# A change to a kernel

A Trainium2 kernel in raw Bass. Each change is traced through the code before it is run; then its result is given, and at the end why.

## The inputs

From the reference program:

~~~python
kernel_name = 'mk_sandwich_d4_jaxref_r4_51ba25'
~~~

The reference program's inputs, by name, type and shape:

~~~text
L0_attn_x: float32 [4, 1024, 256]
L0_attn_w_q: float32 [256, 256]
L0_attn_w_k: float32 [256, 256]
L0_attn_w_v: float32 [256, 256]
L0_attn_w_o: float32 [256, 256]
L0_ffn_W: float32 [256, 256]
L0_ffn_b: float32 [256]
L0_ffn_lora_down: float32 [4, 100]
L0_ffn_lora_up: float32 [50, 4]
L0_ffn_down_aux: float32 [100, 256]
L0_ffn_up_aux: float32 [256, 50]
L1_attn_Wq: float32 [256, 256]
L1_attn_bq: float32 [256]
L1_attn_Wk: float32 [256, 32]
L1_attn_bk: float32 [32]
L1_attn_Wv: float32 [256, 32]
L1_attn_bv: float32 [32]
L1_attn_Wo: float32 [256, 256]
L1_attn_bo: float32 [256]
L1_ffn_gate_w: float32 [256, 16]
L1_ffn_gate_b: float32 [16]
L1_ffn_shared_wg: float32 [256, 128]
L1_ffn_shared_wu: float32 [256, 128]
L1_ffn_shared_wd: float32 [128, 256]
L1_ffn_experts_wg: float32 [16, 256, 128]
L1_ffn_experts_wu: float32 [16, 256, 128]
L1_ffn_experts_wd: float32 [16, 128, 256]
L2_attn_in_proj_w: float32 [1024, 256]
L2_attn_conv_w: float32 [512, 1, 4]
L2_attn_conv_b: float32 [512]
L2_attn_x_proj_w: float32 [96, 512]
L2_attn_dt_proj_w: float32 [512, 64]
L2_attn_dt_proj_b: float32 [512]
L2_attn_A_log: float32 [512, 16]
L2_attn_D: float32 [512]
L2_attn_out_proj_w: float32 [256, 512]
L2_ffn_w1_w: float32 [1024, 256]
L2_ffn_w1_s: float32 [1024]
L2_ffn_w2_w: float32 [1024, 256]
L2_ffn_w2_s: float32 [1024]
L2_ffn_h1_w: float32 [1024, 1024]
L2_ffn_h1_s: float32 [1024]
L2_ffn_h2_w: float32 [1024, 1024]
L2_ffn_h2_s: float32 [1024]
L2_ffn_w3_w: float32 [256, 1024]
L2_ffn_w3_s: float32 [256]
L3_attn_Wq: float32 [256, 256]
L3_attn_Wk: float32 [256, 256]
L3_attn_Wv: float32 [256, 256]
L3_attn_Wo: float32 [256, 256]
L3_attn_rel_emb: float32 [32, 16]
L3_ffn_W1: float32 [1024, 256]
L3_ffn_b1: float32 [1024]
L3_ffn_W2: float32 [256, 1024]
L3_ffn_b2: float32 [256]
~~~

## The kernel

This version passes the check below. Parts that the changes do not touch are left out, as marked.

~~~python
from contextlib import ExitStack
import numpy as np
import concourse.bass as bass
from concourse import mybir
F32 = mybir.dt.float32
BF16 = mybir.dt.bfloat16
I32 = mybir.dt.int32
U32 = mybir.dt.uint32
ALU = mybir.AluOpType
ACT = mybir.ActivationFunctionType
AX = mybir.AxisListType.X
P = 128
BATCH, SEQ, D = 4, 1024, 256
TOKENS = BATCH * SEQ
TILES = TOKENS // P
KC = D // P
BT = 4
TB = BT * P
NB = TILES // BT
SEQ_TILES = SEQ // P
HEADS, HD = 16, 16
SPLIT = 6
STACK = SPLIT * HD
LN_EPS = 1e-5
def wait(eng, sem, value):
    if not isinstance(value, int) or value > 0:
        eng.wait_ge(sem, value)
# ... lines 28 to 39 left out
        self.ident = ctx.enter_context(nc.sbuf_tensor("ident", [P, P], F32))
        self.identb = ctx.enter_context(nc.sbuf_tensor("identb", [P, P], BF16))
# ... lines 42 to 44 left out
        self.psum = ctx.enter_context(nc.psum_tensor("banks", [P, 8, 512], F32))
class Scope:
    def __init__(self, nc, ctx, name):
        self.nc, self.ctx, self.name, self.sems = nc, ctx, name, []
        ctx.callback(self.release)
    def sb(self, name, shape, dt=F32):
        return self.ctx.enter_context(self.nc.sbuf_tensor(f"{self.name}_{name}", shape, dt))
    def sem(self, name):
        self.sems.append(self.nc.alloc_semaphore(f"{self.name}_{name}"))
        return self.sems[-1]
    def release(self):
        for sem in self.sems:
# ... lines 57 to 60 left out
        self.chip, self.nc = chip, chip.nc
# ... lines 62 to 87 left out
    def __init__(self, chip, s, source=None):
        self.chip, self.nc, self.source = chip, chip.nc, source
        self.rows = s.sb("pre_rows", [P, BT, D])
# ... lines 91 to 93 left out
        self.turned = s.sem("turned")
# ... lines 95 to 121 left out
    def __init__(self, chip, s, bank, source=None):
        self.chip, self.nc = chip, chip.nc
# ... lines 124 to 126 left out
        self.rows = s.sb("post_rows", [P, BT, D])
# ... lines 128 to 142 left out
        loaded, cleared = s.sem("loaded"), s.sem("cleared")
        block = ctx.enter_context(nc.Block())
        @block.sync
        def _(sp):
            sp.dma_start(chip.x[:], x_in.rearrange("(t p) d -> p t d", p=P)).then_inc(loaded, 16)
            sp.wait_ge(loaded, 16)
        @block.gpsimd
        def _(g):
            for t, fill in ((chip.ident, 0.0), (chip.identb, 0.0), (chip.ones, 1.0),
                            (chip.eps, LN_EPS), (chip.mhalf, -0.5)):
                nc.gpsimd.memset(t[:], fill)
            g.drain()
            for t in (chip.ident, chip.identb):
                nc.gpsimd.affine_select(out=t[:], in_=t[:], compare_op=ALU.not_equal, fill=1.0,
                                        base=0, pattern=[[-1, P]], channel_multiplier=1)
# ... lines 158 to 161 left out
        stored = s.sem("stored")
        block = ctx.enter_context(nc.Block())
        @block.sync
        def _(sp):
            sp.dma_start(x_out.rearrange("(t p) d -> p t d", p=P), chip.x[:]).then_inc(stored, 16)
            sp.wait_ge(stored, 16)
def projection(chip, name, weight, bias=None, source=None, lora=None):
# ... lines 169 to 174 left out
        loaded, weight_ready = s.sem("loaded"), s.sem("weight_ready")
# ... lines 176 to 185 left out
        block = ctx.enter_context(nc.Block())
        @block.sync
        def _(sp):
            sp.dma_start(w[:], weight.rearrange("(c p) n -> p c n", p=P)).then_inc(loaded, 16)
            if bias is not None:
                sp.dma_start(b[:], bias).then_inc(loaded, 16)
            if lora:
                for t, a in ((ld, down_t), (la, down_aux), (lu, up_t), (lx, up_aux_t)):
                    sp.dma_start(t[:], a).then_inc(loaded, 16)
# ... lines 195 to 234 left out
            def step(n, parity):
                if not (isinstance(n, int) and n == NB - 1):
                    pre.vector(v, n + 1)
                wait(v, projected, n + 1)
                post.vector(v, n)
            paired(v, NB, step)
        @block.gpsimd
        def _(g):
            pre.gpsimd(g, 0)
            def step(n, parity):
                if not (isinstance(n, int) and n == NB - 1):
                    pre.gpsimd(g, n + 1)
                post.gpsimd(g, n)
            paired(g, NB, step)
        @block.scalar
        def _(act):
            pre.scalar(act, 0, 0, projected, 0)
            pre.scalar(act, 1, 1, projected, 0)
            def step(n, parity):
                if not (isinstance(n, int) and n >= NB - 2):
                    pre.scalar(act, n + 2, parity, projected, n + 1)
            paired(act, NB, step)
class Parts:
# ... lines 258 to 260 left out
        self.parts = s.sb(name + "_parts", [P, 3, width], BF16)
    def vector(self, v, value, p=P):
        nc, rest, parts = self.nc, self.rest, self.parts
# ... lines 264 to 270 left out
def attention_inputs(chip, name, wq, wk, wv, scratch, v_sb, rope=None, scale=1.0):
    nc = chip.nc
    with ExitStack() as ctx:
# ... lines 274 to 277 left out
        loaded = s.sem("loaded")
# ... lines 279 to 282 left out
        stored = [s.sem("q_stored"), s.sem("k_stored")]
# ... lines 284 to 287 left out
        banks = [chip.psum[:, 2:4, :], chip.psum[:, 4:6, :]]
        v_bank = chip.psum[:, 6:8, :].rearrange("p b (k d) -> p (b k) d", d=D)
        block = ctx.enter_context(nc.Block())
        @block.sync
        def _(sp):
# ... lines 293 to 297 left out
            def step(n, parity):
                for j in range(2):
                    wait(sp, cut[j], n + 1)
                    for part in range(3):
                        rows = scratch[j, part, :, bass.ds(n * TB, TB)]
                        for c in range(KC):
                            to = rows.rearrange("(h c e) t -> c h e t", c=KC, e=HD // KC)[c] if rope else \
                                rows[c * P:(c + 1) * P, :]
                            sp.dma_start(to, qk[j].parts[:, part, c * TB:(c + 1) * TB]).then_inc(stored[j], 16)
            paired(sp, NB, step)
            for j in range(2):
                sp.wait_ge(stored[j], 96 * NB)
# ... lines 310 to 333 left out
        def _(act):
            pre.scalar(act, 0, 0, v_done, 0)
            pre.scalar(act, 1, 1, v_done, 0)
            def step(n, parity):
                wait(act, v_done, n + 1)
                nc.scalar.copy(v_sb[:, bass.ds(n * BT, BT), :, 0:HD],
                               v_bank.rearrange("p k (h d) -> p k h d", d=HD)).then_inc(v_used, 1)
                if not (isinstance(n, int) and n >= NB - 2):
                    pre.scalar(act, n + 2, parity, v_done, n + 1)
            paired(act, NB, step)
        @block.gpsimd
        def _(g):
            nc.gpsimd.memset(v_sb[:, :, :, HD:HD + 1], 1.0)
            pre.gpsimd(g, 0)
            def step(n, parity):
                if not (isinstance(n, int) and n == NB - 1):
                    pre.gpsimd(g, n + 1)
            paired(g, NB, step)
        @block.vector
        def _(v):
# ... lines 354 to 356 left out
            def step(n, parity):
                if not (isinstance(n, int) and n == NB - 1):
                    pre.vector(v, n + 1)
                for j, done in ((0, q_done), (1, k_done)):
# ... lines 361 to 373 left out
                    else:
                        nc.vector.tensor_scalar(turned_qk[:], banks[j], scale if j == 0 else 1.0, None,
                                                ALU.mult).then_inc(used[j], 1)
                        v.drain()
                    wait(v, stored[j], n * 96)
                    qk[j].vector(v, turned_qk[:].rearrange("p c t -> p (c t)")).then_inc(cut[j], 1)
            paired(v, NB, step)
def attention_core(chip, name, scratch, v_sb, y, scale, bias=None):
    nc = chip.nc
# ... lines 383 to 417 stand in the diff
            base = (j * 3 + first) * part + batch * SEQ
            return bass.AP(tensor=scratch.tensor, offset=base + head * HD * TOKENS,
                           ap=[[stride * part, count], [TOKENS, HD], [1, SEQ]])
        @block.sync
        def _(sp):
# ... lines 423 to 429 stand in the diff
                    for g in groups:
                        sp.dma_start(stack[row:row + g[2] * HD, :], source(j, g, head, b))\
                            .then_inc(stacked[b], 16)
                        row += g[2] * HD
            def load_band(head):
                parity, at = head % 2, head * 2 * SEQ
                if not isinstance(head, int):
                    parity, at, loaded = bass.ds(sp.snap(parity), 1), sp.snap(at), sp.snap(32 * head)
                    sp.wait_ge(band_ready, loaded)
                    sp.wait_ge(band_used, loaded)
# ... lines 440 to 447 stand in the diff
                load(0, b, True)
            if bias:
                sp.wait_ge(band_ready, 32)
                load_band(1)
            for b in range(BATCH):
                load(1, b)
            with sp.Fori(2, HEADS) as head:
                if bias:
# ... lines 456 to 649 stand in the diff
            for i in range(8):
# ... lines 651 to 670 stand in the diff
    HT = hidden // P
    ROUND = 1.5 * 2 ** 23
    with ExitStack() as ctx:
        s = Scope(nc, ctx, name)
        wa, wb = s.sb("wa", [P, KC, hidden]), s.sb("wb", [P, HT, D])
        bias1, bias2 = s.sb("bias1", [P, HT]), s.sb("bias2", [1, D])
        t = s.sb("t", [P, KC * hidden])
# ... lines 678 to 680 left out
        loaded, summed, totals, ternary = s.sem("loaded"), s.sem("summed"), s.sem("totals"), s.sem("ternary")
        hid_ready, hid_used, projected = s.sem("hid_ready"), s.sem("hid_used"), s.sem("projected")
        block = ctx.enter_context(nc.Block())
        @block.sync
        def _(sp):
            sp.dma_start(wa[:], w1.rearrange("(c p) n -> p c n", p=P)).then_inc(loaded, 16)
            sp.dma_start(wb[:], w2.rearrange("(c p) n -> p c n", p=P)).then_inc(loaded, 16)
            sp.dma_start(bias1[:], b1).then_inc(loaded, 16)
            sp.dma_start(bias2[:], b2).then_inc(loaded, 16)
# ... lines 690 to 716 left out
        def _(v):
            v.wait_ge(loaded, 64)
            for i, w in enumerate((wa, wb)):
                last = nc.vector.tensor_reduce(out=sums[:, i:i + 1], in_=w[:].rearrange("p a b -> p (a b)"),
                                               axis=AX, op=ALU.add, apply_absolute_value=True)
# ... lines 722 to 740 left out
            def step(n, parity):
                if not (isinstance(n, int) and n == NB - 1):
                    pre.vector(v, n + 1)
                wait(v, projected, n + 1)
                post.vector(v, n)
            paired(v, NB, step)
        @block.gpsimd
        def _(g):
            pre.gpsimd(g, 0)
            def step(n, parity):
                if not (isinstance(n, int) and n == NB - 1):
                    pre.gpsimd(g, n + 1)
                post.gpsimd(g, n)
            paired(g, NB, step)
        @block.scalar
        def _(act):
            act.wait_ge(loaded, 64)
            pre.scalar(act, 0, 0, projected, 0)
            def step(n, parity):
                if not (isinstance(n, int) and n == NB - 1):
                    pre.scalar(act, n + 1, 1 - parity, hid_ready, n * HT)
                wait(act, projected, n)
                for j in range(HT):
                    wait(act, hid_ready, n * HT + j + 1)
                    nc.scalar.activation(h[:, j, :], chip.psum[:, 4 + j % 4, :], ACT.Gelu,
                                         bias=bias1[:, j:j + 1]).then_inc(hid_used, 1)
            paired(act, NB, step)
def gated_mlp(chip, name, w1, w2, h1, h2, w3, scales, s3):
# ... lines 769 to 771 left out
    with ExitStack() as ctx:
# ... lines 773 to 783 left out
        loaded, loaded_h = s.sem("loaded"), s.sem("loaded_h")
# ... lines 785 to 787 left out
        block = ctx.enter_context(nc.Block())
        @block.sync
        def _(sp):
            for t, a in ((wa, w1), (wb, w2)):
                sp.dma_start(t[:], a.rearrange("(c p) n -> p c n", p=P)).then_inc(loaded, 16)
            sp.dma_start(sc[:], scales).then_inc(loaded, 16)
            sp.dma_start(so[:], bass.AP(tensor=s3.tensor, offset=0, ap=[[0, P], [1, D]])).then_inc(loaded, 16)
            for t, a in ((wh[0], h1), (wh[1], h2), (wo, w3)):
                sp.dma_start(t[:], a.rearrange("(c p) n -> p c n", p=P)).then_inc(loaded_h, 16)
# ... lines 797 to 834 left out
        def _(act):
            act.wait_ge(loaded, 64)
            pre.scalar(act, 0, 0, projected, 0)
            def step(n, parity):
                for j in range(HT):
                    wait(act, pair_ready, n * HT + j + 1)
                    wait(act, pair_used, n * HT + j - 1)
                    nc.scalar.activation(gate[:, j % 2, :], chip.psum[:, 4 + 2 * (j % 2), :], ACT.Silu,
                                         scale=sc[:, 0, j:j + 1]).then_inc(gate_ready, 1)
# ... lines 844 to 878 left out
        def _(g):
            pre.gpsimd(g, 0)
            def step(n, parity):
                if not (isinstance(n, int) and n == 0):
                    post.gpsimd(g, n - 1)
                if not (isinstance(n, int) and n == NB - 1):
                    pre.gpsimd(g, n + 1)
            paired(g, NB, step)
            post.gpsimd(g, NB - 1)
# ... lines 888 to 909 left out
        loaded, loaded_w = s.sem("loaded"), s.sem("loaded_w")
# ... lines 911 to 913 left out
        block = ctx.enter_context(nc.Block())
        @block.sync
        def _(sp):
            sp.dma_start(gw[:], gate_w.rearrange("(c p) n -> p c n", p=P)).then_inc(loaded, 16)
            sp.dma_start(gb[:], gate_b).then_inc(loaded, 16)
            sp.dma_start(iota[:], bass.AP(tensor=iota_row.tensor, offset=0, ap=[[0, P], [1, experts]]))\
                .then_inc(loaded, 16)
            sp.dma_start(w[:], w_up).then_inc(loaded_w, 16)
            sp.dma_start(wo[:], wd.rearrange("e p n -> p e n")).then_inc(loaded_w, 16)
# ... lines 923 to 1033 left out
        def _(g):
            pre.gpsimd(g, 0)
            def step(n, parity):
                if not (isinstance(n, int) and n == NB - 1):
                    pre.gpsimd(g, n + 1)
                post.gpsimd(g, n)
            paired(g, NB, step)
def windowed_inputs(chip, name, w_in, b_in, k_bias, v_bias, scratch, k_scratch, v_scratch, window):
    nc = chip.nc
    KV = k_scratch.shape[1]
    half, padded, v_rows = window // 2, SEQ + window, v_scratch.shape[1]
# ... lines 1045 to 1052 left out
        loaded, zeroed = s.sem("loaded"), s.sem("zeroed")
        q_done, kv_done, q_used, k_used = s.sem("q_done"), s.sem("kv_done"), s.sem("q_used"), s.sem("k_used")
        v_ready, q_cut, k_cut = s.sem("v_ready"), s.sem("q_cut"), s.sem("k_cut")
# ... lines 1056 to 1060 left out
        block = ctx.enter_context(nc.Block())
# ... lines 1062 to 1102 left out
        def _(g):
            nc.gpsimd.memset(zeros[:], 0.0).then_inc(zeroed, 1)
            pre.gpsimd(g, 0)
            def step(n, parity):
                if not (isinstance(n, int) and n == NB - 1):
                    pre.gpsimd(g, n + 1)
            paired(g, NB, step)
# ... lines 1110 to 1139 left out
            def step(n, parity):
                wait(act, kv_done, n + 1)
                if not (isinstance(n, int) and n < 2):
                    pairs = n // 2 if isinstance(n, int) else (n - parity) // 2
                    wait(act, v_stored[parity], 16 * pairs)
                nc.scalar.copy(v_f[:, parity], v_bank).then_inc(v_ready, 1)
                if not (isinstance(n, int) and n >= NB - 2):
                    pre.scalar(act, n + 2, parity, kv_done, n + 1)
# ... lines 1148 to 1169 left out
def windowed_core(chip, name, scratch, k_scratch, v_scratch, y, window, band_mask):
    nc = chip.nc
    KV = k_scratch.shape[1]
    GROUPS = KV // HD
    PER = HEADS // GROUPS
    padded, CH = SEQ + window, v_scratch.shape[1] // P
    KEYS = P + window
# ... lines 1177 to 1179 left out
        q_st = [s.sb(f"q_st{i}", [P, SEQ], BF16) for i in range(BATCH)]
        k_st = s.sb("k_st", [P, GROUPS, BATCH, padded], BF16)
        v_sb = s.sb("v", [P, BATCH, CH, KV])
        mask = s.sb("mask", [P, KEYS], BF16)
        probs = [s.sb(f"probs{i}", [P, BT, KEYS]) for i in range(2)]
        near, rest = [s.sb(f"near{i}", [P, BT, P]) for i in range(2)], [s.sb(f"rest{i}", [P, BT, P]) for i in range(2)]
        negmax, sums, inv = s.sb("negmax", [P, 2, BT]), s.sb("sums", [P, 2, BT]), s.sb("inv", [P, BT])
        loaded = s.sem("loaded")
        stacked = [s.sem(f"stacked{i}") for i in range(BATCH)]
        scored, max_ready, exp_ready = s.sem("scored"), s.sem("max_ready"), s.sem("exp_ready")
        turned, near_ready, rest_ready = s.sem("turned"), s.sem("near_ready"), s.sem("rest_ready")
        pv_done, pv_used = s.sem("pv_done"), s.sem("pv_used")
# ... lines 1192 to 1195 left out
        block = ctx.enter_context(nc.Block())
# ... lines 1197 to 1324 left out
def selective_scan(chip, name, a):
    nc = chip.nc
    inner, states = a["log"].shape[1] * P, a["log"].shape[2]
# ... lines 1328 to 1331 left out
    with ExitStack() as ctx:
# ... lines 1333 to 1348 left out
        loaded, decay_ready, decay_exp = s.sem("loaded"), s.sem("decay_ready"), s.sem("decay_exp")
# ... lines 1350 to 1359 left out
        block = ctx.enter_context(nc.Block())
        @block.sync
        def _(sp):
            for t, src in ((w_in, a["w_in"].rearrange("(c p) n -> p c n", p=P)),
                           (w_x, a["w_x"].rearrange("(c p) n -> p c n", p=P)), (w_dt, a["w_dt"]),
                           (w_out, a["w_out"].rearrange("(c p) n -> p c n", p=P)), (taps, a["taps"]),
                           (conv_b, a["conv_b"]), (dt_b, a["dt_b"]), (skip, a["skip"]), (decay, a["log"])):
                sp.dma_start(t[:], src).then_inc(loaded, 16)
# ... lines 1368 to 1385 left out
        def _(pe):
            pe.wait_ge(loaded, 144)
            pre.tensor(pe, 0)
            def step(n, parity):
# ... lines 1390 to 1410 left out
                def spread(st):
# ... lines 1412 to 1436 left out
        def _(act):
# ... lines 1438 to 1440 left out
            def step(n, parity):
# ... lines 1442 to 1459 left out
                def copy_bc(st):
                    wait(act, bc_done, n * states + st + 1)
                    wait(act, hc_ready, n * UNITS + (st - 1) * CT)
                    nc.scalar.copy(bc[:, st % 2], chip.psum[:, 2:4, :]).then_inc(bc_ready, 1)
# ... lines 1464 to 1476 left out
        def _(v):
# ... lines 1478 to 1486 left out
            def step(n, parity):
# ... lines 1488 to 1504 left out
                nc.vector.tensor_scalar(t3[:], t2[:], 1.0, None, ALU.add).then_inc(one_ready, 1)
# ... lines 1506 to 1516 left out
                nc.vector.tensor_tensor(u[:], dt[:], xs[:], ALU.mult).then_inc(u_ready, 1)
                def scan(k):
# ... lines 1519 to 1522 left out
                    nc.vector.tensor_tensor_scan(out=h[:, k % 2], data0=da[:, k % 2], data1=dbx[:, k % 2],
                                                 initial=start, op0=ALU.mult, op1=ALU.add).then_inc(h_ready, 1)
# ... lines 1525 to 1546 left out
                nc.vector.tensor_tensor(t1[:], t1[:], zs[:], ALU.mult).then_inc(y_ready, 1)
# ... lines 1548 to 1551 left out
def build(nc, a, out):
    with ExitStack() as ctx:
        chip = Chip(nc, ctx)
        load_tokens(chip, a["x"])
        scratch = nc.dram_tensor("qk_parts", (2, 3, D, TOKENS), BF16).ap()
        if "L0_attn" in PHASES:
            with ExitStack() as own:
                y = own.enter_context(nc.sbuf_tensor("l0_y", [P, TILES, D], F32))
                with ExitStack() as inner:
                    v_sb = inner.enter_context(nc.sbuf_tensor("l0_v", [P, TILES, HEADS, HD + 1], F32))
# ... lines 1562 to 1568 left out
        if "L1_attn" in PHASES:
            window = 64
            padded = SEQ + window
            k_scratch = nc.dram_tensor("k_parts", (3, 2 * HD, BATCH, padded), BF16).ap()
            v_scratch = nc.dram_tensor("v_padded", (BATCH, -(-padded // P) * P, 2 * HD), F32).ap()
            with ExitStack() as own:
                y = own.enter_context(nc.sbuf_tensor("l1_y", [P, TILES, D], F32))
                windowed_inputs(chip, "l1q", a["l1_w"], a["l1_bq"], a["l1_bk"], a["l1_bv"], scratch,
                                k_scratch, v_scratch, window)
                windowed_core(chip, "l1s", scratch, k_scratch, v_scratch, y, window, a["l1_mask"])
                projection(chip, "l1o", a["l1_wo"], a["l1_bo"], source=y)
        if "L1_ffn" in PHASES:
            mixture(chip, "l1f", a["l1f_gate_w"], a["l1f_gate_b"], a["l1f_up"], a["l1f_wd"], a["iota"])
        if "L2_attn" in PHASES:
            selective_scan(chip, "l2s", {n[4:]: v for n, v in a.items() if n.startswith("l2s_")})
        if "L2_ffn" in PHASES:
# ... lines 1585 to 1601 stand in the diff
        store_tokens(chip, out)
def layout(i):
    t = lambda m: np.ascontiguousarray(np.asarray(m).T)
    row = lambda m: np.ascontiguousarray(np.asarray(m).reshape(1, -1))
    cols = lambda m: np.asarray(m).reshape(-1, P).T
    a = {"x": np.asarray(i["L0_attn_x"]).reshape(TOKENS, D)}
    a.update(l0f_w=t(i["L0_ffn_W"]), l0f_b=row(i["L0_ffn_b"]), l0f_down=t(i["L0_ffn_lora_down"]),
             l0f_down_aux=np.asarray(i["L0_ffn_down_aux"]), l0f_up=t(i["L0_ffn_lora_up"]),
             l0f_up_aux=t(i["L0_ffn_up_aux"]))
    halves = lambda m: np.ascontiguousarray(
        np.asarray(m).reshape(HEADS, HD // 2, 2, D).transpose(3, 2, 0, 1).reshape(D, D))
    a.update(l0_wq=halves(i["L0_attn_w_q"]), l0_wk=halves(i["L0_attn_w_k"]), l0_wv=t(i["L0_attn_w_v"]),
             l0_wo=t(i["L0_attn_w_o"]))
    angle = np.power(np.float32(10000.0), np.float32(2.0) * np.arange(HD // 2, dtype=np.float32) / np.float32(HD))
    theta = np.arange(SEQ, dtype=np.float32)[None, :] * np.tile(angle, HEADS)[:, None]
    a.update(rope_cos=np.cos(theta), rope_sin=np.sin(theta))
    a.update(l3_wq=t(i["L3_attn_Wq"]), l3_wk=t(i["L3_attn_Wk"]), l3_wv=t(i["L3_attn_Wv"]), l3_wo=t(i["L3_attn_Wo"]),
             l3_rel=np.asarray(i["L3_attn_rel_emb"]))
    a["l1_w"] = np.concatenate([np.asarray(i[f"L1_attn_W{n}"]) for n in "qkv"], axis=1)
    a.update(l1_bq=np.asarray(i["L1_attn_bq"]).reshape(-1, P).T, l1_bk=np.asarray(i["L1_attn_bk"]).reshape(-1, 1),
             l1_bv=row(i["L1_attn_bv"]), l1_wo=np.asarray(i["L1_attn_Wo"]), l1_bo=row(i["L1_attn_bo"]))
# ... lines 1623 to 1625 left out
    a.update(l2s_w_in=t(i["L2_attn_in_proj_w"]), l2s_w_x=t(i["L2_attn_x_proj_w"]), l2s_w_dt=t(i["L2_attn_dt_proj_w"]),
             l2s_w_out=t(i["L2_attn_out_proj_w"]), l2s_taps=by_channel(i["L2_attn_conv_w"]),
             l2s_conv_b=cols(i["L2_attn_conv_b"]), l2s_dt_b=cols(i["L2_attn_dt_proj_b"]),
             l2s_skip=cols(i["L2_attn_D"]), l2s_log=by_channel(i["L2_attn_A_log"]))
# ... lines 1630 to 1632 left out
    a.update(l3f_w1=t(i["L3_ffn_W1"]), l3f_b1=cols(i["L3_ffn_b1"]), l3f_w2=t(i["L3_ffn_W2"]),
             l3f_b2=row(i["L3_ffn_b2"]))
# ... lines 1635 to 1639 left out
    a.update(l1f_gate_w=np.asarray(i["L1_ffn_gate_w"]), l1f_gate_b=row(i["L1_ffn_gate_b"]),
             l1f_up=np.stack([shared(n).reshape(17, KC, P, P).transpose(2, 0, 1, 3) for n in ("wg", "wu")], axis=2),
             l1f_wd=shared("wd"),
             iota=np.arange(16, dtype=np.float32).reshape(1, -1))
    return a
def buckets(distance):
    n = np.abs(distance)
    far = 8 + (np.log(np.maximum(n, 1).astype(np.float32) / np.float32(8)) / np.float32(np.log(16.0))
# ... lines 1648 to 1660 left out
~~~

## The check

Each version is built for the chip and then run in the instruction-level simulator with its race detector on. The run must end, and the outputs must be finite and agree with the reference within bounds. A version can fail by a data race, a semaphore race, a deadlock, NaN or inf, wrong values, a read of memory that it has not written, or a refusal by the build. The simulator fills memory that was never written with NaN and refuses most reads of bytes that still belong to an earlier tile.

## Change 1, to the kernel above

~~~diff
--- before.py
+++ after.py
@@ -383,35 +383,54 @@
     items = HEADS * BATCH
     QT = SEQ_TILES
     SLOTS = BATCH
-    BW = SEQ + (QT - 1) * P
+    NEAR = 3 * P
+    KINDS = 3
     with ExitStack() as ctx:
         s = Scope(nc, ctx, name)
         q_st = [s.sb(f"q_st{i}", [P, SEQ], BF16) for i in range(SLOTS)]
         k_st = [s.sb(f"k_st{i}", [P, SEQ], BF16) for i in range(SLOTS)]
         probs = [s.sb(f"probs{i}", [P, QT, SEQ]) for i in range(2)]
+        vs = [s.sb(f"vs{i}", [P, QT, HD + 1]) for i in range(2)]
+        turned_from = s.sb("turned_from", [P, SEQ])
         negmax = s.sb("negmax", [P, QT])
         nm = s.sb("nm", [P, 2, QT], BF16)
-        rsum = s.sb("rsum", [P, QT])
-        trash = s.sb("trash", [P, SEQ], BF16) if bias else None
+        rsum = s.sb("rsum", [P, QT // 2, BATCH])
         stacked = [s.sem(f"stacked{i}") for i in range(SLOTS)]
-        ones_ready = s.sem("ones_ready")
-        stack_used = s.sem("stack_used")
+        ones_ready, oT_zeroed = s.sem("ones_ready"), s.sem("oT_zeroed")
         s1_ready, s1_used = s.sem("s1_ready"), s.sem("s1_used")
         s2_ready, s2_used = s.sem("s2_ready"), s.sem("s2_used")
         max_ready = s.sem("max_ready")
         row_turned, row_ready = s.sem("row_turned"), s.sem("row_ready")
-        pv_done, pv_used = s.sem("pv_done"), s.sem("pv_used")
+        v_ready = s.sem("v_ready")
+        pv_done, evacuated = s.sem("pv_done"), s.sem("evacuated")
+        turned, normed = s.sem("turned"), s.sem("normed")
         if bias:
-            band = chip.x[:].rearrange("p t d -> p (t d)")[:, 0:4 * BW]\
-                .rearrange("p (h j c) -> p h j c", h=2, j=2)
+            band = s.sb("band", [P, 2, 2, NEAR])
+            far = bias[2]
+            far_now = [s.sb(f"far_now{i}", [P, KINDS]) for i in range(2)]
+            parts = s.sb("parts", [P, QT, KINDS])
             band_ready = s.sem("band_ready")
             band_used = s.sem("band_used")
             biased = s.sem("biased")
-        s1 = [chip.psum[:, 2 * i:2 * i + 2, :].rearrange("p b t -> p (b t)") for i in range(2)]
-        s2 = [chip.psum[:, 4 + i, :] for i in range(2)]
+        s1 = chip.psum[:, 0:2, :].rearrange("p b t -> p (b t)")
+        s2 = [chip.psum[:, 2 + i, :] for i in range(2)]
+        outT = [chip.psum[:, 4 + i, :] for i in range(2)]
         row_bank = chip.psum[:, 6, :].bitcast(BF16)
-        out = chip.psum[:, 7, 0:QT * (HD + 1)].rearrange("p (t d) -> p t d", d=HD + 1)
+        out = chip.psum[:, 7, :].rearrange("p (t b d) -> p t b d", t=QT // 2, b=BATCH)
         block = ctx.enter_context(nc.Block())
+        def near(t):
+            first = SEQ - (t + 2) * P
+            lo = max(0, first)
+            return lo, min(SEQ, first + NEAR), lo - first
+        def pieces(t, half):
+            lo, hi = half * 512, (half + 1) * 512
+            if not bias:
+                return [(1, lo, hi)]
+            n0, n1, _ = near(t)
+            cuts = [(0, lo, min(hi, n0)), (2, max(lo, n1), hi), (1, max(lo, n0), min(hi, n1))]
+            return [c for c in cuts if c[1] < c[2]]
+        NEARS = [(t, half) for t in range(QT) for half in range(2)
+                 if any(kind == 1 for kind, _, _ in pieces(t, half))]
         def source(j, parts, head, batch):
             first, stride, count = parts
             part = D * TOKENS
@@ -423,7 +442,7 @@
             def load(head, b, first=False):
                 it = head * BATCH + b
                 if not first:
-                    wait(sp, stack_used, it - SLOTS + 1)
+                    wait(sp, s2_ready, (it - SLOTS + 1) * 2 * QT)
                 for j, stack, groups in ((0, q_st[b], ((0, 1, 3), (0, 1, 2), (0, 1, 1))),
                                          (1, k_st[b], ((0, 0, 3), (1, 0, 2), (2, 0, 1)))):
                     row = 0
@@ -440,8 +459,8 @@
                 for j in range(2):
                     rows = bias[1 - j]
                     sp.dma_start(band[:, parity, j, :],
-                                 bass.AP(tensor=rows.tensor, offset=rows.offset + at,
-                                         ap=[[1, P], [1, BW]])).then_inc(band_ready, 16)
+                                 bass.AP(tensor=rows.tensor, offset=rows.offset + SEQ - 2 * P + at,
+                                         ap=[[1, P], [1, NEAR]])).then_inc(band_ready, 16)
             if bias:
                 load_band(0)
             for b in range(BATCH):
@@ -456,194 +475,234 @@
                     load_band(head)
                 for b in range(BATCH):
                     load(head, b)
-        def columns(row, half):
+        def columns(row, lo, hi):
             if not bias:
-                return row[:, half * 512:(half + 1) * 512]
-            end = SEQ - 1 - (half + 1) * 512
-            return row[:, SEQ - 1 - half * 512:end if end >= 0 else None:-1]
+                return row[:, lo:hi]
+            end = SEQ - 1 - hi
+            return row[:, SEQ - 1 - lo:end if end >= 0 else None:-1]
         def moving(stack, rows, half):
-            return columns(stack[0:rows, :], half)
+            return columns(stack[0:rows, :], half * 512, (half + 1) * 512)
         def steps(eng, step):
-            step(-1, 3, (1,))
-            step(0, 0, (1, 2))
+            step(-2, 2, "b")
+            step(-1, 3, "ab")
+            step(0, 0, "ab2")
             for m in range(1, 5):
-                step(m, m % 4, (1, 2, 3))
+                step(m, m % 4, "ab23")
             with eng.Fori(1, items // 4 - 1) as i:
                 for m in range(1, 5):
-                    step(4 * i + m, m % 4, (1, 2, 3))
-            for m in range(items - 3, items - 1):
-                step(m, m % 4, (1, 2, 3))
-            step(items - 1, 3, (2, 3))
-            step(items, 0, (3,))
+                    step(4 * i + m, m % 4, "ab23t" if m == 1 else "ab23")
+            step(items - 3, 1, "ab23t")
+            step(items - 2, 2, "a23")
+            step(items - 1, 3, "23")
+            step(items, 0, "3")
+            step(items + 1, 1, "t")
         def head_of(it, b):
             return it // BATCH if isinstance(it, int) else (it - b) // BATCH
+        def tile(it, m, slot, passes):
+            if slot % 2 or ("b" if slot >= 8 else "a") not in passes:
+                return None
+            ahead = 2 if slot >= 8 else 1
+            return it + ahead, (m + ahead) % 4, (slot // 2 + 4) % 8
         @block.tensor
         def _(pe):
+            def pass1(item, b, t):
+                if t == 0:
+                    wait(pe, stacked[b], 96 * (head_of(item, b) + 1))
+                wait(pe, s1_used, item * QT + t)
+                for half in range(2):
+                    last = nc.tensor.matmul(s1[:, half * 512:(half + 1) * 512],
+                                            q_st[b][0:STACK, t * P:(t + 1) * P],
+                                            moving(k_st[b], STACK, half), start=True, stop=True)
+                last.then_inc(s1_ready, 1)
+            def rows(item):
+                wait(pe, max_ready, item + 1)
+                wait(pe, row_ready, item)
+                for t in range(QT):
+                    last = nc.tensor.transpose(row_bank[STACK:STACK + 2, t * P:(t + 1) * P],
+                                               nm[:, :, t], chip.identb[:])
+                last.then_inc(row_turned, 1)
+            def pass2(item, b, t, half):
+                if t == 0 and half == 0:
+                    wait(pe, row_ready, item + 1)
+                    wait(pe, ones_ready, 1)
+                wait(pe, s2_used, item * 2 * QT + 2 * t + half - 1)
+                nc.tensor.matmul(s2[half], k_st[b][0:STACK + 2, t * P:(t + 1) * P],
+                                 moving(q_st[b], STACK + 2, half), start=True, stop=True)\
+                    .then_inc(s2_ready, 1)
+            def pass3(item, b, half, kt):
+                if kt == 0:
+                    wait(pe, v_ready, item + 1)
+                    wait(pe, evacuated, item * 2 + half - 1)
+                wait(pe, s2_used, item * 2 * QT + 2 * kt + half + 1)
+                last = nc.tensor.matmul(outT[half][b * 32:b * 32 + HD + 1, :], vs[b % 2][:, kt, :],
+                                        probs[b % 2][:, kt, half * 512:(half + 1) * 512],
+                                        start=(kt == 0), stop=(kt == QT - 1))
+                if kt == QT - 1:
+                    last.then_inc(pv_done, 1)
+            def turn(head, part):
+                wait(pe, evacuated, 2 * BATCH * (head + 1))
+                wait(pe, normed, 2 * head + part)
+                for j in range(QT // 2):
+                    t = part * (QT // 2) + j
+                    last = nc.tensor.transpose(out[:, j], turned_from[:, t * P:(t + 1) * P], chip.ident[:])
+                last.then_inc(turned, 1)
             def step(it, m, passes):
-                nxt, b1, b2, b3 = it + 1, (m + 1) % 4, m, (m + 3) % 4
-                prev = it - 1
-                def pass1(t):
-                    if 1 not in passes:
-                        return
-                    if t == 0:
-                        wait(pe, stacked[b1], 96 * (head_of(nxt, b1) + 1))
-                    wait(pe, s1_used, nxt * QT + t - 1)
-                    for half in range(2):
-                        last = nc.tensor.matmul(s1[t % 2][:, half * 512:(half + 1) * 512],
-                                                q_st[b1][0:STACK, t * P:(t + 1) * P],
-                                                moving(k_st[b1], STACK, half),
-                                                start=True, stop=True)
-                    last.then_inc(s1_ready, 1)
-                def rows():
-                    if 2 not in passes:
-                        return
-                    wait(pe, max_ready, it + 1)
-                    wait(pe, row_ready, it)
-                    for t in range(QT):
-                        last = nc.tensor.transpose(row_bank[STACK:STACK + 2, t * P:(t + 1) * P],
-                                                   nm[:, :, t], chip.identb[:])
-                    last.then_inc(row_turned, 1)
-                def pass2(t):
-                    if 2 not in passes:
-                        return
-                    if t == 0:
-                        wait(pe, row_ready, it + 1)
-                        wait(pe, ones_ready, 1)
-                    for half in range(2):
-                        wait(pe, s2_used, it * 2 * QT + 2 * t + half - 1)
-                        last = nc.tensor.matmul(s2[half], k_st[b2][0:STACK + 2, t * P:(t + 1) * P],
-                                                moving(q_st[b2], STACK + 2, half),
-                                                start=True, stop=True)
-                        last.then_inc(s2_ready, 1)
-                        if t == QT - 1 and half == 1:
-                            pe.drain()
-                            pe.sem_inc(stack_used, 1)
-                def pass3(t):
-                    if 3 not in passes:
-                        return
-                    if t == 0:
-                        wait(pe, s2_used, (prev + 1) * 2 * QT)
-                        wait(pe, pv_used, prev)
-                    h = head_of(prev, b3)
-                    for kt in range(QT):
-                        last = nc.tensor.matmul(out[:, t, :],
-                                                probs[m_par(b3)][:, kt, t * P:(t + 1) * P],
-                                                v_sb[:, b3 * QT + kt, h, :],
-                                                start=(kt == 0), stop=(kt == QT - 1))
-                    if t == QT - 1:
-                        last.then_inc(pv_done, 1)
-                pass1(0)
-                pass1(1)
-                pass3(0)
-                rows()
-                pass3(1)
-                pass3(2)
-                pass2(0)
-                for t in range(2, QT):
-                    pass1(t)
-                    pass2(t - 1)
-                    if t + 1 < QT:
-                        pass3(t + 1)
-                pass2(QT - 1)
-            m_par = lambda b: b % 2
+                for slot in range(16):
+                    job = tile(it, m, slot, passes)
+                    if job:
+                        pass1(*job)
+                    if slot in (2, 6) and "t" in passes:
+                        turn(head_of(it - 2, 3), slot // 4)
+                    if slot == 11 and "a" in passes:
+                        rows(it + 1)
+                    if "3" in passes:
+                        pass3(it - 1, (m + 3) % 4, slot // 8, slot % 8)
+                    if "2" in passes:
+                        pass2(it, m, slot // 2, slot % 2)
             steps(pe, step)
         @block.vector
         def _(v):
             for i in range(SLOTS):
                 last = nc.vector.memset(k_st[i][STACK:STACK + 2, :], 1.0)
             last.then_inc(ones_ready, 1)
+            nc.vector.memset(turned_from[:], 0.0).then_inc(oT_zeroed, 1)
             if bias:
+                nc.vector.memset(parts[:], 3e38)
+                v.drain()
                 v.sem_inc(band_used, 32)
+            def band_at(item, b, j, lo, width):
+                head = head_of(item, b)
+                return band[:, head % 2 if isinstance(head, int) else bass.ds(head % 2, 1), j, lo:lo + width]
+            def maximum(item, b, t):
+                if t == 0:
+                    v.drain()
+                    if bias and b == 0:
+                        wait(v, band_ready, 32 * (head_of(item, b) + 1))
+                wait(v, s1_ready, item * QT + t + 1)
+                if not bias:
+                    nc.vector.tensor_reduce(out=negmax[:, t:t + 1], in_=s1, axis=AX, op=ALU.max,
+                                            negate=True).then_inc(s1_used, 1)
+                    return
+                lo, hi, at = near(t)
+                nc.vector.tensor_tensor(s1[:, lo:hi], s1[:, lo:hi], band_at(item, b, 0, at, hi - lo), ALU.add)
+                for kind, c0, c1 in ((0, 0, lo), (2, hi, SEQ)):
+                    if c0 < c1:
+                        nc.vector.tensor_reduce(out=parts[:, t, kind:kind + 1], in_=s1[:, c0:c1], axis=AX,
+                                                op=ALU.max, negate=True)
+                v.drain()
+                nc.vector.tensor_reduce(out=parts[:, t, 1:2], in_=s1[:, lo:hi], axis=AX, op=ALU.max,
+                                        negate=True).then_inc(s1_used, 1)
+            def add_bias(item, b, t, half):
+                for kind, c0, c1 in pieces(t, half):
+                    if kind != 1:
+                        continue
+                    part = s2[half][:, c0 - half * 512:c1 - half * 512]
+                    lo, _, at = near(t)
+                    wait(v, s2_ready, item * 2 * QT + 2 * t + half + 1)
+                    nc.vector.tensor_tensor(part, part, band_at(item, b, 1, at + c0 - lo, c1 - c0), ALU.add)\
+                        .then_inc(biased, 1)
+                if (t, half) == NEARS[-1] and b == BATCH - 1:
+                    v.drain()
+                    v.sem_inc(band_used, 32)
+            def cut_maximum(item, b):
+                v.drain()
+                if bias:
+                    head = head_of(item, b)
+                    mine = far[:, head:head + 1, :] if isinstance(head, int) else far[:, bass.ds(head, 1), :]
+                    nc.vector.tensor_tensor(parts[:], parts[:], mine.to_broadcast([P, QT, KINDS]),
+                                            ALU.subtract)
+                    v.drain()
+                    nc.vector.tensor_reduce(out=negmax[:], in_=parts[:], axis=AX, op=ALU.min)
+                    v.drain()
+                    nc.vector.memset(parts[:, 0:2, 2:3], 3e38)
+                    nc.vector.memset(parts[:, QT - 2:QT, 0:1], 3e38)
+                    wait(v, s2_used, (item - 1) * 2 * QT)
+                wait(v, row_turned, item)
+                nc.vector.tensor_copy(nm[:, 0, :], negmax[:])
+                if bias:
+                    nc.vector.tensor_copy(far_now[b % 2][:].unsqueeze(1), mine)
+                v.drain()
+                nc.vector.tensor_tensor(nm[:, 1, :], negmax[:], nm[:, 0, :], ALU.subtract)\
+                    .then_inc(max_ready, 1)
+            def copy_v(item, b):
+                h = head_of(item, b)
+                wait(v, pv_done, 2 * (item - 1))
+                nc.vector.tensor_copy(vs[b % 2][:], v_sb[:, b * QT:(b + 1) * QT, h, :]).then_inc(v_ready, 1)
+            def normalise(head, part):
+                v.drain()
+                wait(v, turned, 2 * head + part + 1)
+                nc.vector.reciprocal(rsum[:], out[:, :, :, HD])
+                v.drain()
+                rows = y[:, :, bass.ds(head * HD, HD)].rearrange("p (b t) d -> p t b d", b=BATCH)
+                nc.vector.tensor_tensor(rows[:, part * QT // 2:(part + 1) * QT // 2], out[:, :, :, 0:HD],
+                                        rsum[:].unsqueeze(3).to_broadcast([P, QT // 2, BATCH, HD]),
+                                        ALU.mult).then_inc(normed, 1)
             def step(it, m, passes):
-                nxt, b1, b3 = it + 1, (m + 1) % 4, (m + 3) % 4
-                prev = it - 1
-                def band_at(item, b, j, lo, width):
-                    head = head_of(item, b)
-                    return band[:, head % 2 if isinstance(head, int) else bass.ds(head % 2, 1), j, lo:lo + width]
-                def maximum(t):
-                    if 1 not in passes:
-                        return
-                    if bias and t == 0 and b1 == 0:
-                        wait(v, band_ready, 32 * (head_of(nxt, b1) + 1))
-                    wait(v, s1_ready, nxt * QT + t + 1)
-                    if bias:
-                        nc.vector.tensor_tensor(s1[t % 2], s1[t % 2],
-                                                band_at(nxt, b1, 0, t * P, SEQ), ALU.add)
-                        v.drain()
-                    nc.vector.tensor_reduce(out=negmax[:, t:t + 1], in_=s1[t % 2], axis=AX, op=ALU.max,
-                                            negate=True).then_inc(s1_used, 1)
-                def add_bias(t):
-                    if not bias or 2 not in passes:
-                        return
-                    for half in range(2):
-                        wait(v, s2_ready, it * 2 * QT + 2 * t + half + 1)
-                        last = nc.vector.tensor_tensor(
-                            s2[half], s2[half], band_at(it, m, 1, t * P + half * 512, 512), ALU.add)
-                        last.then_inc(biased, 1)
-                    if t == QT - 1 and m == BATCH - 1:
-                        v.drain()
-                        v.sem_inc(band_used, 32)
-                def cut_maximum():
-                    if 1 not in passes:
-                        return
-                    v.drain()
-                    nc.vector.tensor_copy(nm[:, 0, :], negmax[:])
-                    v.drain()
-                    nc.vector.tensor_tensor(nm[:, 1, :], negmax[:], nm[:, 0, :], ALU.subtract)\
-                        .then_inc(max_ready, 1)
-                def normalise():
-                    if 3 not in passes:
-                        return
-                    wait(v, pv_done, prev + 1)
-                    nc.vector.reciprocal(rsum[:], out[:, :, HD])
-                    v.drain()
-                    h = head_of(prev, b3)
-                    nc.vector.tensor_tensor(y[:, b3 * QT:(b3 + 1) * QT, bass.ds(h * HD, HD)], out[:, :, 0:HD],
-                                            rsum[:].unsqueeze(2).to_broadcast([P, QT, HD]), ALU.mult)\
-                        .then_inc(pv_used, 1)
-                v.drain()
-                maximum(0)
-                maximum(1)
-                for t in range(2, QT):
-                    add_bias(t - 2)
-                    maximum(t)
-                cut_maximum()
-                add_bias(QT - 2)
-                add_bias(QT - 1)
-                normalise()
+                for slot in range(16):
+                    if slot == 8 and "a" in passes:
+                        cut_maximum(it + 1, (m + 1) % 4)
+                    job = tile(it, m, slot, passes)
+                    if job:
+                        maximum(*job)
+                    if slot in (4, 8) and "t" in passes:
+                        normalise(head_of(it - 2, 3), slot // 8)
+                    if slot == 12 and "2" in passes:
+                        copy_v(it, m)
+                    if bias and "2" in passes:
+                        add_bias(it, m, slot // 2, slot % 2)
             steps(v, step)
         @block.scalar
         def _(act):
+            act.wait_ge(oT_zeroed, 1)
+            def exponential(item, b, t, half):
+                mine = pieces(t, half)
+                if t == 0 and half == 0:
+                    wait(act, pv_done, 2 * (item - 1))
+                wait(act, s2_ready, item * 2 * QT + 2 * t + half + 1)
+                for kind, c0, c1 in mine:
+                    if bias and kind == 1:
+                        wait(act, biased, item * len(NEARS) + NEARS.index((t, half)) + 1)
+                    add = {} if kind == 1 else {"bias": far_now[b % 2][:, 2 - kind:3 - kind]}
+                    last = nc.scalar.activation(columns(probs[b % 2][:, t, :], c0, c1),
+                                                s2[half][:, c0 - half * 512:c1 - half * 512],
+                                                ACT.Exp, scale=scale, **add)
+                last.then_inc(s2_used, 1)
+            def evacuate(item, b, half):
+                wait(act, pv_done, 2 * item + half + 1)
+                if b == 0:
+                    wait(act, turned, 2 * head_of(item, b))
+                nc.scalar.copy(turned_from[b * 32:b * 32 + HD + 1, half * 512:(half + 1) * 512],
+                               outT[half][b * 32:b * 32 + HD + 1, :]).then_inc(evacuated, 1)
             def step(it, m, passes):
-                if 2 not in passes:
-                    return
-                wait(act, row_turned, it + 1)
-                nc.scalar.copy(q_st[m][STACK:STACK + 2, :], row_bank[STACK:STACK + 2, :]).then_inc(row_ready, 1)
-                wait(act, pv_done, it - 1)
-                for t in range(QT):
-                    for half in range(2):
-                        wait(act, biased if bias else s2_ready, it * 2 * QT + 2 * t + half + 1)
-                        nc.scalar.activation(columns(probs[m % 2][:, t, :], half), s2[half],
-                                             ACT.Exp, scale=scale).then_inc(s2_used, 1)
+                for slot in range(16):
+                    if "2" in passes:
+                        exponential(it, m, slot // 2, slot % 2)
+                    if slot in (9, 15) and "3" in passes:
+                        evacuate(it - 1, (m + 3) % 4, slot // 10)
+                    if slot == 12 and "a" in passes:
+                        wait(act, row_turned, it + 2)
+                        nc.scalar.copy(q_st[(m + 1) % 4][STACK:STACK + 2, :], row_bank[STACK:STACK + 2, :])\
+                            .then_inc(row_ready, 1)
             steps(act, step)
-def bias_tables(chip, name, rel_emb, onehot, tables, spill):
+def bias_tables(chip, name, rel_emb, onehot, tables, far):
     nc = chip.nc
     buckets = rel_emb.shape[0]
     with ExitStack() as ctx:
         s = Scope(nc, ctx, name)
         emb, hot = s.sb("emb", [buckets, HEADS]), s.sb("hot", [buckets, 4 * SEQ])
+        ends = s.sb("ends", [buckets, 2, P])
         vals = s.sb("vals", [HEADS, 4 * SEQ])
         loaded, made, copied, stored = s.sem("loaded"), s.sem("made"), s.sem("copied"), s.sem("stored")
+        spread, far_made = s.sem("spread"), s.sem("far_made")
         block = ctx.enter_context(nc.Block())
         @block.sync
         def _(sp):
             sp.dma_start(emb[:], rel_emb).then_inc(loaded, 16)
             sp.dma_start(hot[:], onehot).then_inc(loaded, 16)
-            sp.dma_start(spill, chip.x[:]).then_inc(stored, 16)
             sp.wait_ge(copied, 1)
             sp.dma_start(tables.rearrange("j h i -> h j i"), vals[:].rearrange("h (j i) -> h j i", j=2))\
                 .then_inc(stored, 16)
-            sp.wait_ge(stored, 32)
+            sp.wait_ge(stored, 16)
         @block.tensor
         def _(pe):
             pe.wait_ge(loaded, 32)
@@ -651,20 +710,23 @@
                 last = nc.tensor.matmul(chip.psum[0:HEADS, i, :], emb[:], hot[:, i * 512:(i + 1) * 512],
                                         start=True, stop=True)
             last.then_inc(made, 1)
+            pe.wait_ge(spread, 1)
+            pe.wait_ge(copied, 1)
+            for i in range(2):
+                last = nc.tensor.matmul(chip.psum[:, i, 0:HEADS], ends[:, i, :], emb[:], start=True, stop=True)
+            last.then_inc(far_made, 1)
         @block.vector
         def _(v):
+            v.wait_ge(loaded, 32)
+            for i, at in enumerate((2 * SEQ - 2, 0)):
+                last = nc.vector.tensor_copy(ends[:, i, :], hot[:, at:at + 1].to_broadcast([buckets, P]))
+            last.then_inc(spread, 1)
+            nc.vector.memset(far[:, :, 1:2], 0.0)
             v.wait_ge(made, 1)
             nc.vector.tensor_copy(vals[:].rearrange("h (b i) -> h b i", b=8), chip.psum[0:HEADS]).then_inc(copied, 1)
-def reload_tokens(chip, name, spill):
-    nc = chip.nc
-    with ExitStack() as ctx:
-        s = Scope(nc, ctx, name)
-        loaded = s.sem("loaded")
-        block = ctx.enter_context(nc.Block())
-        @block.sync
-        def _(sp):
-            sp.dma_start(chip.x[:], spill).then_inc(loaded, 16)
-            sp.wait_ge(loaded, 16)
+            v.wait_ge(far_made, 1)
+            for i in range(2):
+                nc.vector.tensor_copy(far[:, :, 2 * i], chip.psum[:, i, 0:HEADS])
 def ternary_mlp(chip, name, w1, b1, w2, b2):
     nc = chip.nc
     hidden = w1.shape[1]
@@ -1585,17 +1647,16 @@
             gated_mlp(chip, "l2f", a["l2f_w1"], a["l2f_w2"], a["l2f_h1"], a["l2f_h2"], a["l2f_w3"],
                       a["l2f_scales"], a["l2f_s3"])
         if "L3_attn" in PHASES:
-            spill = nc.dram_tensor("tokens", (P, TILES, D), F32).ap()
             tables = nc.dram_tensor("bias_tables", (2, HEADS, 2 * SEQ), F32).ap()
             with ExitStack() as own:
                 y = own.enter_context(nc.sbuf_tensor("l3_y", [P, TILES, D], F32))
                 with ExitStack() as inner:
                     v_sb = inner.enter_context(nc.sbuf_tensor("l3_v", [P, TILES, HEADS, HD + 1], F32))
+                    far = inner.enter_context(nc.sbuf_tensor("l3_far", [P, HEADS, 3], F32))
                     attention_inputs(chip, "l3q", a["l3_wq"], a["l3_wk"], a["l3_wv"], scratch, v_sb,
                                      scale=HD ** -0.5)
-                    bias_tables(chip, "l3b", a["l3_rel"], a["onehot"], tables, spill)
-                    attention_core(chip, "l3s", scratch, v_sb, y, 1.0, bias=(tables[0], tables[1]))
-                    reload_tokens(chip, "l3r", spill)
+                    bias_tables(chip, "l3b", a["l3_rel"], a["onehot"], tables, far)
+                    attention_core(chip, "l3s", scratch, v_sb, y, 1.0, bias=(tables[0], tables[1], far))
                 projection(chip, "l3o", a["l3_wo"], source=y)
         if "L3_ffn" in PHASES:
             ternary_mlp(chip, "l3f", a["l3f_w1"], a["l3f_b1"], a["l3f_w2"], a["l3f_b2"])
~~~

### Trace

1. Hunks in order.
 - Setup: `BW` gives way to `NEAR = 3 * P` and `KINDS = 3`. Added are `vs`, `turned_from`, `far_now`, `parts` and an SBUF `band` of [P,2,2,384]. PSUM: `s1` banks 0-1, `s2` 2-3, `outT` 4-5, `row_bank` 6, `out` 7. Helpers `near`, `pieces`, `NEARS`.
 - Sync: `load` waits on `s2_ready` in place of `stack_used`; band DMAs shrink to 384 columns.
 - `steps`/`tile`: passes become letters, 16 slots per step.
 - Tensor: `pass3` yields the transposed output in `outT`; `turn` transposes it into bank 7.
 - Vector: bias added only on near columns; far maxima corrected by `far`; `copy_v`, `normalise`.
 - Scalar: exp split into pieces, `evacuate`, row copy at slot 12.
 - `bias_tables` makes `far`; the spill and `reload_tokens` go.

2. Space in L3: probs 64 KiB, x 32, y 32, v_sb 34, q/k stacks 16, band 6, turned_from 4, vs about 1. That is near 189 KiB plus small tensors, against about 208 usable. It closes well clear of the limit.

3. Slot schedule. Slots 8,10,12,14 give tiles 0-3 of item it+2; slots 0,2,4,6 give tiles 4-7 of item it+1. Step -2 starts item 0, step -1 finishes it, step 61 ("ab23t") starts item 63 and step 62 finishes it. The loop has i=1..14, so it=5..60. Every item is covered once. "t" runs at it=5 (head 0), 9, ..., 61 (head 14), 65 (head 15).

4. Bias indices. Tile t, column x has table index tP+p+x. `first = SEQ-(t+2)P`, and the band starts at SEQ-2P, so band column x-first gives the same index. Columns below lo have index at most 894, a distance of at least 129; columns from hi on have index at least 1152, again 129 or more. The bucket formula 8+8·log(n/8)/log 16, as far as it is printed, suggests saturation there; the clamping line is left out. In `s1` kind 0 is large keys, so table 0 at 2046, `far[...,0]`. In `s2` kind 0 is key far below query, so `far_now[:, 2]`, and `2 - kind` selects that. It agrees.

5. Missing far pieces: kind 2 is empty at t=0,1 and kind 0 at t=6,7. The reset memsets write 3e38 to exactly `parts[:, 0:2, 2:3]` and `parts[:, QT-2:QT, 0:1]`, after a drain. `maximum` drains at t=0 before overwriting `parts`. Initial fill is followed by a drain. Closed.

6. Can `far_now[b%2]` be overwritten early? `wait(v, s2_used, (item - 1) * 2 * QT)` covers all exps up to item-2. Its reader follows drain, `max_ready`, `row_turned`. Closed.

7. Does `pass3` read probabilities too soon? Under bias `columns` reverses, so exp half 0 writes probs columns 512..1023, while `pass3` half 0 reads 0..511, written by exp half 1. Its own wait is only item*16+2kt+1, one short. But the preceding step's last `pass2` on the same engine waited for item*16+14, covering kt 0..6. Step it's `pass2` at slot 1 waits for item*16+16, before kt=7 at slot 7. Ordered.

8. Reuse of q/k stacks: `(it - 3) * 16` on `s2_ready` means pass2 of item it-4 is finished, including the earlier pass1. Head 1 loads it=4 after 16. Rows 96:98 are outside the DMA. `row_ready` and `row_turned` order the copied rows. Closed.

9. Output path. `outT[half]` reuse waits for 2·item+half-1 evacuations, the count for the same half of item-1. `turn` at it=5 waits for 8 evacuations, met at step 4 slot 15. `turned_from` is not refilled until `turned` is 2·head. Bank 7: part 1's turn waits for `normed` 2·head+1, given by vector slot 4, before PE slot 6. No cycle. The zeroed rows of `turned_from` are memset before use.

10. Band: `band_used` rises by 32 at (7,0) of b=3, which is `NEARS[-1]`. Starting at 32, it is 64 after head 0, the value head 2 waits for. NEARS holds (0,1),(1,1),(2,1),(3,0),(3,1),(4,0),(4,1),(5,0),(6,0),(7,0): 10, matching one `biased` increment each.

11. Do vector and scalar touch one `s2` bank together? For t=0, half 1, `pieces` gives `(0, 512, 768)` then `(1, 768, 1024)`. Scalar executes `wait(act, s2_ready, ...)` with value item*16+2, and then the exp of kind 0 at once, reading columns 0..255 of bank 3 on all partitions. `wait(act, biased, ...)` stands only under `kind == 1`, which comes last.
 Vector waits for the very same `s2_ready` value and then runs `tensor_tensor(part, part, band...)`, reading and writing columns 256..511 of bank 3. No semaphore lies between these two instructions; both are released by one matmul.
 The bytes are disjoint, so no value depends on the order. The Trainium skill's PSUM page, however, states that two engines in one bank and quadrant collide even at disjoint columns, ScalarE against VectorE included, and that banks must be guarded whole.
 The removed code had scalar wait on `biased` for the whole half. The same exposure exists at (1,1), (2,1), (3,0), (3,1), (4,0), (4,1), (5,0), (6,0) and (7,0): each has a far piece too. L0 is not exposed, having no bias.

12. `bias_tables`: the far matmuls wait for `spread` and `copied`, so banks 0-1 have been read; `far` columns 0, 1 and 2 are all written. `out[:, j]` is a contiguous [P,4,32] destination for a 128-column transpose; whether the builder accepts that shape is not shown.

13. Weighing: values, counts and slots trace cleanly, and no deadlock appears. The standing fault is the unordered scalar read and vector write in banks 2 and 3 during L3, in every item. It is a bank conflict if the detector works on whole banks, as the hardware rule does; a detector on bytes alone would let it through. The forecast is a race report on `s2`.

Verdict before the run: it fails with a data race (chance of passing: 36 in 100).

### Result

The version failed with a data race.

~~~text
PsumBankConflict: PSUM bank conflict (core 0): DVE READ(banks) and the earlier Activation READ(banks) both use PSUM bank 3, partitions 0-31, and nothing orders them: the earlier instruction is Activation instruction #3060 and engine DVE is only synchronized with Activation instructions through #3058.
Prior Instruction I-26546 : ACT Activation wait:S[l3s_s2_ready]>=2 out=[dt.float32@l3s_probs0_set+511:[[8192, 128], [-1, 256]]] in=[dt.float32@banks_set+1536:[[4096, 128], [1, 256]], dt.float32@l3s_far_now0_set+2:[[3, 128], [1, 1]], 1, 0] func=ActivationFunctionType.Exp 
Current Instruction I-25306 : DVE TensorTensor wait:S[l3s_s2_ready]>=2 out=[dt.float32@banks_set+1792:[[4096, 128], [1, 256]]] in=[dt.float32@banks_set+1792:[[4096, 128], [1, 256]], dt.float32@l3s_band_set+384:[[1536, 128], [1, 256]]] op=AluOpType.add  update:S[l3s_biased]++1
~~~

## Trying a fix

Step 11: Activation #3060, far piece, and DVE I-25306 meet in bank 3 after `s2_ready` >= 2. The `biased` wait must precede every piece. Also `pass3` at step 64 has no `pass2` ahead: its half 0, `kt` 7 wait reaches 1023, but exponential 1024 writes those columns.

~~~diff
--- before.py
+++ after.py
@@ -534,5 +534,5 @@
                     wait(pe, v_ready, item + 1)
                     wait(pe, evacuated, item * 2 + half - 1)
-                wait(pe, s2_used, item * 2 * QT + 2 * kt + half + 1)
+                wait(pe, s2_used, item * 2 * QT + 2 * kt + 2)
                 last = nc.tensor.matmul(outT[half][b * 32:b * 32 + HD + 1, :], vs[b % 2][:, kt, :],
                                         probs[b % 2][:, kt, half * 512:(half + 1) * 512],
@@ -660,7 +660,7 @@
                     wait(act, pv_done, 2 * (item - 1))
                 wait(act, s2_ready, item * 2 * QT + 2 * t + half + 1)
+                if bias and (t, half) in NEARS:
+                    wait(act, biased, item * len(NEARS) + NEARS.index((t, half)) + 1)
                 for kind, c0, c1 in mine:
-                    if bias and kind == 1:
-                        wait(act, biased, item * len(NEARS) + NEARS.index((t, half)) + 1)
                     add = {} if kind == 1 else {"bias": far_now[b % 2][:, 2 - kind:3 - kind]}
                     last = nc.scalar.activation(columns(probs[b % 2][:, t, :], c0, c1),
~~~

Every exponential on a half with near columns now follows the vector add, so the two engines never share the bank. Its `biased` count is unchanged and was already needed before `s2_used`, so no cycle arises. `pass3` now waits for both halves of its key tile, which earlier `pass2` work supplies. No space changes. The remaining risk is a later fault in L3 that the first stop hid, such as the saturation of the left-out bucket formula. Chance of passing: 83 in 100.

The patched version passed the check.

The run confirms that the patched version passes; it was not run on a chip. The bank conflict is cured. The `pass3` hunk was not tested alone, so no run shows that it was needed; the case for it rests on the code.

Given up is the overlap of a far Exp with the add in its bank, which was the fault itself. In L0, half 0 of `pass3` also waits for one Exp more than it reads. Listing kind 1 first in `cuts` would order the bank as well.

## Why change 1 failed

Two engines must be ordered per PSUM bank and quadrant, whatever the columns. The rule comes from the message and the Trainium skill's PSUM page. Before the change, scalar waited on `biased` for the whole half.

On a chip. The two would do harm if they overlapped: the page measured ScalarE against VectorE at disjoint columns, reads included, as error 1004 with wrong data.

The second rule is that a read must follow the write of the same bytes. By the code, the read of item 63, half 0, kt=7 broke it; no run reported this.

The trace in hindsight. Step 11 decided it: same cause, bank and instruction pair as the message. The result settles step 13's doubt whether the detector works on whole banks.

Step 7 holds for kt 0..6, but for kt=7 it is false in step 64, the last that runs `pass3`: "Step it's `pass2` at slot 1 waits ... Ordered." Step 64 has passes "3" and no `pass2`. The wait value there is 1008+14+1 = 1023, and the preceding step's last `pass2` waited only for 1022. With `2 * kt + 2` it is 1024, so the patched version lacks the fault. Step 13's "values, counts and slots trace cleanly" falls with it.

Step 4 leaned on left-out bucket lines, and step 12 left the transpose shape open; the patched version keeps that shape and passes.

To carry over. When an operation on a PSUM bank is split so that only some columns wait for another engine, check that the operations on its other columns, in the same quadrants, are ordered against that engine too. When an order is borrowed from a neighbouring pass's waits, test it in every step where that pass is absent, as in step 64 here.
